# A change to a kernel

A Trainium2 kernel in Tile for eight cores. Each change is traced through the code before it is run; then its result is given, and at the end why.

## The inputs

From the reference program:

~~~python
kernel_name = 'mk_conv_seq_d2_conv_nchw96_r2_7472c2'
~~~

The reference program's inputs, by name, type and shape, before any split over the cores:

~~~text
x: bfloat16 [8, 48, 96, 96]
L0_conv_w_f: bfloat16 [192, 96, 3, 3]
L0_conv_b_f: bfloat16 [192]
L0_conv_w_b: bfloat16 [192, 96, 3, 3]
L0_conv_b_b: bfloat16 [192]
L0_conv_w_proj: bfloat16 [48, 96]
L0_conv_gamma: bfloat16 [48]
L0_conv_beta: bfloat16 [48]
L1_conv_w_pw1: bfloat16 [288, 48]
L1_conv_bn1_g: bfloat16 [288]
L1_conv_bn1_b: bfloat16 [288]
L1_conv_bn1_m: bfloat16 [288]
L1_conv_bn1_v: bfloat16 [288]
L1_conv_w_dw: bfloat16 [288, 1, 3, 3]
L1_conv_bnd_g: bfloat16 [288]
L1_conv_bnd_b: bfloat16 [288]
L1_conv_bnd_m: bfloat16 [288]
L1_conv_bnd_v: bfloat16 [288]
L1_conv_w_pw2: bfloat16 [48, 288]
L1_conv_bn2_g: bfloat16 [48]
L1_conv_bn2_b: bfloat16 [48]
L1_conv_bn2_m: bfloat16 [48]
L1_conv_bn2_v: bfloat16 [48]
L1_conv_w_mask: bfloat16 [1, 48]
L1_conv_b_mask: bfloat16 [1]
L1_conv_w_sal: bfloat16 [288, 48]
L1_conv_b_sal: bfloat16 [288]
~~~

## The kernel

This version passes the check below.

~~~python
import concourse.bass as bass
import concourse.tile as tile
from concourse import mybir
from concourse.libnrt import PhysicalAddress, get_dma_mask_from_physical, logical_to_physical_core_id
BF = mybir.dt.bfloat16
F16 = mybir.dt.float16
F32 = mybir.dt.float32
ACTF = mybir.ActivationFunctionType
ALU = mybir.AluOpType
AX = mybir.AxisListType
N_CORES = 8
C = 48
H = 96
W = 96
WP = W + 2
HID = 288
KC = 3
CK = HID // KC
NPAIR = H // 2
NP1 = NPAIR + 1
NG = 9
GC = 16
BIG = 1.0e30
TOPK = 144
def input_shard_spec():
    return {"x": (("core_a", "core_b", "hbm"), None, None, None)}
def kernel(tc, ins, outs):
    nc = tc.nc
    out = outs[0]
    ins = {k: v[:] for k, v in ins.items()}
    out = out[:]
    x = ins["x"][0]
    from contextlib import ExitStack
    with ExitStack() as es:
        const = es.enter_context(tc.sbuf_pool(name="const", bufs=1))
        big = es.enter_context(tc.sbuf_pool(name="big", bufs=1))
        EL = 24 * 5 * W
        ebuf = [big.tile([128, EL], BF, name=f"ebuf{c}") for c in range(2)]
        ebuf += [big.tile([128, max(24 * n * W, n // 2 * NP1 * W)], BF, name=f"ebuft{n}") for n in (3, 2, 1)]
        xs = ebuf[0][:, 0:H * WP].rearrange("p (a b) -> p a b", b=WP)
        hs = ebuf[1][:, 0:H * WP].bitcast(F16).rearrange("p (a b) -> p a b", b=WP)
        Y = big.tile([128, NP1, W], F32, name="Y")
        X1 = big.tile([128, NP1, WP], F16, name="X1")
        XP = ebuf[3][:, 0:NP1 * W].rearrange("p (a b) -> p a b", b=W)
        Wx = const.tile([128, 3, 4, 128], BF, name="Wx")
        Wh = const.tile([128, 3, 4, 128], BF, name="Wh")
        ident = const.tile([128, 128], BF, name="ident")
        identh = const.tile([128, 128], F16, name="identh")
        ones = const.tile([128, 128], BF, name="ones")
        wraw = []
        wrs = ExitStack()
        wrp = wrs.enter_context(tc.sbuf_pool(name="wrp", bufs=1))
        for d, nm in enumerate(("L0_conv_w_f", "L0_conv_w_b")):
            t = wrp.tile([96, 2, 96, 9], BF, name=f"wraw{d}")
            for g in range(2):
                eng = nc.sync if g == 0 else nc.scalar
                eng.dma_start(out=t[:, g], in_=ins[nm][g * 96:(g + 1) * 96].rearrange("o i a b -> o i (a b)"))
            wraw.append(t)
        nc.vector.memset(ones[:], 1.0)
        prime = const.tile([128, 1], F16, name="prime")
        nc.scalar.activation(prime[:], ones[:, 0:1], ACTF.Sigmoid)
        nc.gpsimd.affine_select(out=ident[:], in_=ones[:], pattern=[[-1, 128]],
                                compare_op=ALU.is_equal, fill=0.0, base=0, channel_multiplier=1)
        CH = ((0, 4), (4, 16), (16, 40), (40, 96))
        def xprep(eng, t0, t1):
            for p0 in (32, 96):
                eng.memset(xs[p0:p0 + 32, t0:t1, :], 1.0)
            eng.memset(xs[:, t0:t1, 0:1], 0.0)
            eng.memset(xs[:, t0:t1, WP - 1:WP], 0.0)
        def xload(t0, t1):
            nc.sync.dma_start(out=xs[0:C, t0:t1, 1:W + 1], in_=x[:, t0:t1, :])
            eng = nc.scalar if t0 < 16 else nc.sync
            eng.dma_start(out=xs[64:64 + C, t0:t1, 1:W + 1], in_=x[:, ::-1, :][:, t0:t1, :])
        xprep(nc.vector, *CH[0])
        xload(*CH[0])
        nc.vector.memset(Wx[:], 0.0)
        for d, nm in enumerate(("L0_conv_b_f", "L0_conv_b_b")):
            eng = nc.sync if d == 0 else nc.scalar
            eng.dma_start(out=Wx[48:49, 1, :, d * 64:d * 64 + C],
                          in_=ins[nm].rearrange("(o g c) -> o g c", o=1, g=4))
        nc.gpsimd.memset(Wh[:], 0.0)
        nc.gpsimd.memset(hs[:, :, 0:1], 0.0)
        nc.gpsimd.memset(hs[:, :, WP - 1:WP], 0.0)
        nc.vector.tensor_copy(identh[:], ident[:])
        for ch in CH[1:]:
            xprep(nc.vector if ch[0] == 4 else nc.gpsimd, *ch)
            xload(*ch)
        with tc.psum_pool(name="ptr", bufs=2) as ptr:
            wu = ptr.tile([128, 128], F32, name="wu", tag="wu")
            for _ in range(34):
                nc.tensor.matmul(wu[:], lhsT=ones[:], rhs=ones[:], start=True, stop=True)
            for part, dst in ((0, Wx), (1, Wh)):
                pt = ptr.tile([128, 3, 192], BF, name="pt")
                for d in range(2):
                    for k in range(3):
                        for g in range(2):
                            nc.tensor.transpose(
                                pt[d * 64:d * 64 + C, k, g * 96:(g + 1) * 96],
                                wraw[d][:, g, part * C:(part + 1) * C, 3 + k],
                                ident[0:96, 0:96])
                for d in range(2):
                    o = dst[d * 64:d * 64 + C, :, :, d * 64:d * 64 + C]
                    i = pt[d * 64:d * 64 + C].rearrange("p k (g c) -> p k g c", g=4)
                    if d == 0 or part == 1:
                        nc.vector.tensor_copy(o, i)
                    else:
                        nc.scalar.copy(o, i)
        wrs.close()
        gpool = es.enter_context(tc.sbuf_pool(name="gpool", bufs=2))
        stats = const.tile([128, NPAIR, 6], F32, name="stats")
        PL = const.tile([128, 4, 128], BF, name="PL")
        prm = const.tile([CK, 8, KC], BF, name="prm")
        w1r = const.tile([CK, KC, 48], BF, name="w1r")
        wdr = const.tile([CK, KC, 9], BF, name="wdr")
        wsr = const.tile([CK, KC, 64], BF, name="wsr")
        w2r = const.tile([48, HID], BF, name="w2r")
        w2s = const.tile([48, HID], BF, name="w2s")
        po = const.tile([128, 6], BF, name="po")
        wm = const.tile([128, 1], BF, name="wm")
        w1s = const.tile([CK, KC, 2, 64], BF, name="w1s")
        DR = const.tile([CK, KC, 58], F16, name="DR")
        WS = const.tile([128, HID], F32, name="WS")
        L1C = const.tile([128, NG, 2, GC], BF, name="L1C")
        W2C = const.tile([96, NG, 128], F16, name="W2C")
        LW = const.tile([128, 64], BF, name="LW")
        wm2 = const.tile([128, 2], BF, name="wm2")
        T3 = const.tile([96, 96], BF, name="T3")
        PS = const.tile([128, 2, 64], F32, name="PS")
        identf = const.tile([128, 128], F32, name="identf")
        wp = const.tile([48, 96], BF, name="wp")
        mhalf = const.tile([128, KC], F32, name="mhalf")
        t2c = const.tile([128, 1], F32, name="t2c")
        gneg = const.tile([128, 1], F32, name="gneg")
        onef = const.tile([CK, 1], F32, name="onef")
        epst = const.tile([128, 2], F32, name="epst")
        Lt = const.tile([CK, KC, HID], BF, name="Lt")
        iof = const.tile([CK, NG, 8, GC], BF, name="iof")
        ioi = const.tile([CK, NG * GC], mybir.dt.int32, name="ioi")
        BM = const.tile([128, 3, 3, 2], F16, name="BM")
        DEL = const.tile([128, GC], F16, name="DEL")
        em = const.tile([128, 2, 4], F32, name="em")
        e01 = const.tile([128, 2], F32, name="e01")
        R = big.tile([128, 16, 3, W], F16, name="R")
        mk = big.tile([128, 16, 3, W], BF, name="mk")
        NMt = const.tile([98, WP], F16, name="NMt")
        Mt = const.tile([96, 98], BF, name="Mt")
        Mv = const.tile([96, 2, NP1], BF, name="Mv")
        Ms = const.tile([96, 98], BF, name="Ms")
        def setup_pool():
            g = nc.gpsimd
            g.memset(ebuf[0][:, H * WP:], 0.0)
            g.memset(ebuf[1][:, H * WP:], 0.0)
            for e in ebuf[2:]:
                g.memset(e[:], 0.0)
            for t in (PL, wsr, po, wm, wm2, w1s, LW, L1C, W2C, XP, Mt, Mv):
                g.memset(t[:], 0.0)
            g.dma_start(out=wp[:], in_=ins["L0_conv_w_proj"])
            g.memset(X1[:], 0.0)
            for p0, s0 in ((32, 1), (96, 0)):
                g.memset(XP[p0:p0 + 32, s0:s0 + NPAIR, :], 1.0)
            g.dma_start(out=XP[0:C, 1:NP1, :], in_=x[:, 1::2, :])
            g.dma_start(out=XP[64:64 + C, 0:NPAIR, :], in_=x[:, 0::2, :])
            g.memset(mhalf[:], -0.5)
            g.memset(NMt[:], 1.0)
            g.memset(R[:], 0.0)
            g.memset(Lt[:], 1.0)
            g.memset(BM[:], 1.0)
            g.memset(em[:], 1.0)
            g.dma_start(out=w2r[:], in_=ins["L1_conv_w_pw2"])
            names = ("bn1_g", "bn1_b", "bn1_m", "bn1_v", "bnd_g", "bnd_b", "bnd_m", "bnd_v")
            for j, n in enumerate(names):
                g.dma_start(out=prm[:, j, :], in_=ins["L1_conv_" + n].rearrange("(k p) -> p k", p=CK),
                            allow_slow_non_contiguous=True)
            g.dma_start(out=w1r[:], in_=ins["L1_conv_w_pw1"].rearrange("(k p) c -> p k c", p=CK))
            g.dma_start(out=wsr[:, :, 0:48], in_=ins["L1_conv_w_sal"].rearrange("(k p) c -> p k c", p=CK))
            g.dma_start(out=wsr[:, :, 48:49], in_=ins["L1_conv_b_sal"].rearrange("(k p o) -> p k o", p=CK, o=1),
                        allow_slow_non_contiguous=True)
            g.dma_start(out=wdr[:], in_=ins["L1_conv_w_dw"].rearrange("(k p) o a b -> p k (o a b)", p=CK))
            for hf in range(2):
                b0 = hf * 64
                for j, n in enumerate(("L0_conv_gamma", "L0_conv_beta", "L1_conv_bn2_g", "L1_conv_bn2_b",
                                       "L1_conv_bn2_m", "L1_conv_bn2_v")):
                    g.dma_start(out=po[b0:b0 + 48, j:j + 1], in_=ins[n].rearrange("(p o) -> p o", o=1),
                                allow_slow_non_contiguous=True)
                g.dma_start(out=wm[b0:b0 + 48, :], in_=ins["L1_conv_w_mask"].rearrange("o p -> p o"),
                            allow_slow_non_contiguous=True)
                g.dma_start(out=wm[b0 + 48:b0 + 49, :], in_=ins["L1_conv_b_mask"].rearrange("(p o) -> p o", o=1))
            def fold(name, gg, b, m, v, shape):
                p, n = shape
                sd = const.tile(shape, F32, name=name + "sd")
                s = const.tile(shape, F32, name=name + "s")
                t = const.tile(shape, F32, name=name + "t")
                g.tensor_scalar(sd[:], v, 1e-5, None, op0=ALU.add)
                g.tensor_tensor(sd[:], sd[:], mhalf[0:p, 0:n], op=ALU.pow)
                g.tensor_tensor(s[:], gg, sd[:], op=ALU.mult)
                g.tensor_tensor(t[:], m, s[:], op=ALU.mult)
                g.tensor_tensor(t[:], b, t[:], op=ALU.subtract)
                return s, t
            s1, t1 = fold("f1", prm[:, 0], prm[:, 1], prm[:, 2], prm[:, 3], [CK, KC])
            sdw, tdw = fold("fd", prm[:, 4], prm[:, 5], prm[:, 6], prm[:, 7], [CK, KC])
            s2, t2 = fold("f2", po[:, 2:3], po[:, 3:4], po[:, 4:5], po[:, 5:6], [128, 1])
            for h in range(2):
                for k in range(KC):
                    g.tensor_scalar(w1s[:, k, h, 0:48], w1r[:, k, :], s1[:, k:k + 1], None, op0=ALU.mult)
                g.tensor_copy(w1s[:, :, h, 48:49], t1[:].rearrange("p (k o) -> p k o", o=1))
                g.memset(w1s[:, :, h, 49:50], -BIG)
            g.tensor_scalar(w2s[:], w2r[:], s2[0:48, :], None, op0=ALU.mult)
            g.tensor_copy(t2c[:], t2[:])
            g.memset(epst[:, 0:1], 0.0)
            g.memset(onef[:], 1.0)
            g.memset(epst[:, 1:2], 1e-5)
            g.tensor_scalar(gneg[:], po[:, 0:1], -1.0, None, op0=ALU.mult)
            for k in range(KC):
                g.tensor_scalar(DR[:, k, 0:9], wdr[:, k, :], sdw[:, k:k + 1], None, op0=ALU.mult)
            g.tensor_copy(DR[:, :, 9:10], tdw[:].rearrange("p (k o) -> p k o", o=1))
            for hf in range(2):
                b0 = hf * 64
                g.tensor_copy(LW[b0:b0 + 64, :], wm[b0:b0 + 64, :].broadcast_to([64, 64]))
                g.tensor_copy(wm2[b0:b0 + 64, hf:hf + 1], wm[b0:b0 + 64, :])
            g.tensor_copy(identf[:], ident[:])
            for hf in range(2):
                b0 = hf * 64
                for j in range(2):
                    g.tensor_scalar(PS[b0:b0 + 64, j, :], identf[b0:b0 + 64, b0:b0 + 64], 1.0 / 16, None, op0=ALU.mult)
            for sg_, b in ((1, 1), (-1, 1)):
                src = ones[0:96, 0:96] if sg_ == 1 else T3[:]
                g.affine_select(out=T3[:], in_=src, pattern=[[sg_, 96]], compare_op=ALU.is_ge, fill=0.0, base=b,
                                channel_multiplier=-sg_)
            for k in range(KC):
                g.affine_select(out=Lt[:, k, :], in_=Lt[:, k, :], pattern=[[-1, HID]], compare_op=ALU.is_ge, fill=0.0,
                                base=CK * k - 1, channel_multiplier=1)
            g.iota(ioi[:], pattern=[[1, NG * GC]], base=0, channel_multiplier=0)
            g.tensor_copy(iof[:], ioi[:].rearrange("p (g o c) -> p g o c", o=1, c=GC).broadcast_to([CK, NG, 8, GC]))
            g.affine_select(out=BM[:], in_=BM[:], pattern=[[-16, 3], [-16, 3], [-48, 2]], compare_op=ALU.is_ge, fill=0.0, base=0,
                            channel_multiplier=1)
            g.affine_select(out=BM[:], in_=BM[:], pattern=[[16, 3], [16, 3], [48, 2]], compare_op=ALU.is_ge, fill=0.0, base=15,
                            channel_multiplier=-1)
            g.affine_select(out=em[:], in_=em[:], pattern=[[-16, 2], [-32, 4]], compare_op=ALU.is_ge, fill=0.0, base=0,
                            channel_multiplier=1)
            g.affine_select(out=em[:], in_=em[:], pattern=[[16, 2], [32, 4]], compare_op=ALU.is_ge, fill=0.0, base=15,
                            channel_multiplier=-1)
            g.tensor_tensor(e01[:], em[:, :, 0], em[:, :, 1], op=ALU.add)
            g.tensor_tensor(e01[:], e01[:], em[:, :, 2], op=ALU.add)
            g.tensor_tensor(e01[:], e01[:], em[:, :, 3], op=ALU.add)
            g.tensor_tensor(DEL[:], ident[:, 0:GC], ident[:, GC:2 * GC], op=ALU.add)
            for r in range(2, 8):
                g.tensor_tensor(DEL[:], DEL[:], ident[:, r * GC:(r + 1) * GC], op=ALU.add)
        setup_pool()
        xps = const.tile([128, 2], F32, name="xps")
        with tc.psum_pool(name="pg", bufs=1) as pg, tc.psum_pool(name="pc", bufs=2) as pcp, \
                tc.psum_pool(name="py", bufs=2) as pyp, \
                tc.manual_schedule(engines={mybir.EngineType.PE, mybir.EngineType.Activation, mybir.EngineType.DVE}):
            def bg_proj():
                pt = pyp.tile([128, 2, 48], BF, name="ptl", tag="y")
                nc.tensor.transpose(pt[0:48, 0, :], wp[:, 0:48], ident[0:48, 0:48])
                nc.tensor.transpose(pt[64:112, 0, :], wp[:, 48:96], ident[0:48, 0:48])
                for j in range(2):
                    nc.vector.tensor_copy(PL[0:48, 2 * j, 64 * j:64 * j + 48], pt[0:48, 0, :])
                    nc.vector.tensor_copy(PL[64:112, 2 * j + 1, 64 * j:64 * j + 48], pt[64:112, 0, :])
            def bg_ws(hf):
                b0 = hf * 64
                def f():
                    pt = pyp.tile([128, HID], BF, name="ptr", tag="y")
                    for k in range(KC):
                        nc.tensor.transpose(pt[b0:b0 + 64, k * CK:(k + 1) * CK], wsr[:, k, :], ident[0:CK, 0:CK])
                    nc.vector.tensor_copy(WS[b0:b0 + 64, :], pt[b0:b0 + 64, :])
                return f
            def bg_w2():
                pt = pyp.tile([CK, KC, 48], BF, name="ptw", tag="y")
                for k in range(KC):
                    nc.tensor.transpose(pt[:, k, :], w2s[:, k * CK:(k + 1) * CK], ident[0:48, 0:48])
                nc.vector.tensor_copy(DR[:, :, 10:58], pt[:])
            def bg_xs(j):
                def f():
                    o = gpool.tile([128, NP1 * W // 16], BF, name="xjunk")
                    nc.vector.tensor_scalar(o[:], XP[:].rearrange("p a b -> p (a b)")[:, j * 294:(j + 1) * 294], 1.0, 0.0,
                                            op0=ALU.mult, op1=ALU.add, accum_out=xacc[:, j:j + 1])
                return f
            xacc = const.tile([128, 16], F32, name="xacc")
            bg = {45: bg_proj, 46: bg_ws(0), 47: bg_ws(1), 48: bg_w2}
            for j in range(16):
                bg[29 + j] = bg_xs(j)
            GI, GF, GG, GO = 0, 1, 2, 3
            psg = [pg.tile([128, W], F32, name=f"ps{g}") for g in range(4)]
            def xpart(t, g):
                for k in range(3):
                    nc.tensor.matmul(psg[g][:], lhsT=Wx[:, k, g, :], rhs=xs[:, t, k:k + W],
                                     start=(k == 0), stop=(t == 0 and k == 2))
            def hpart(t, g):
                if t > 0:
                    for k in range(3):
                        nc.tensor.matmul(psg[g][:], lhsT=Wh[:, k, g, :], rhs=hs[:, t - 1, k:k + W],
                                         start=False, stop=(k == 2))
            def slot(p):
                if p == 0:
                    return 64, 128, 0
                if p == NPAIR:
                    return 0, 64, 0
                return 0, 128, p
            def yproj_mm(p):
                mm = []
                if p > 0:
                    mm += [(0, 2 * p - 1), (1, H - 2 * p)]
                if p < NPAIR:
                    mm += [(2, 2 * p), (3, H - 1 - 2 * p)]
                yp = pyp.tile([128, W], F32, name="yp", tag="y")
                for i, (w, r) in enumerate(mm):
                    nc.tensor.matmul(yp[:], lhsT=PL[:, w, :], rhs=hs[:, r, 1:W + 1], start=(i == 0), stop=(i == len(mm) - 1))
                return yp
            def yproj_ev(p, yp):
                lo, hi, s = slot(p)
                nc.scalar.copy(Y[:, p, :], yp[:])
                nc.vector.bn_stats(stats[lo:hi, s, :], yp[lo:hi])
            ysched = {49: [24], 95: [47, 1]}
            for t in range(50, 94, 2):
                ysched[t + 1] = [t // 2]
                ysched[t + 2] = [NPAIR - t // 2]
            for g in (GF, GI, GG, GO):
                xpart(0, g)
            cprev = None
            for t in range(H):
                acts = {}
                for g in (GF, GI, GG, GO):
                    hpart(t, g)
                    a_ = gpool.tile([128, W], F16, name=f"a{g}")
                    nc.scalar.activation(a_[:], psg[g][:], ACTF.Tanh if g == GG else ACTF.Sigmoid)
                    acts[g] = a_
                v = gpool.tile([128, W], F16, name="v")
                u = gpool.tile([128, W], F16, name="u")
                if t > 0:
                    nc.vector.tensor_tensor(v[:], acts[GF][:], cprev[:], op=ALU.mult)
                nc.vector.tensor_tensor(u[:], acts[GI][:], acts[GG][:], op=ALU.mult)
                cn = pcp.tile([128, W], F32, name="cn")
                if t + 1 < H:
                    for g in (GF, GI):
                        xpart(t + 1, g)
                if t > 0:
                    nc.tensor.matmul(cn[:], lhsT=identh[:], rhs=v[:], start=True, stop=False)
                nc.tensor.matmul(cn[:], lhsT=identh[:], rhs=u[:], start=(t == 0), stop=True)
                if t + 1 < H:
                    for g in (GG, GO):
                        xpart(t + 1, g)
                yps = [(p, yproj_mm(p)) for p in ysched.get(t, [])]
                if t < 12:
                    for _ in range(2):
                        wu = pyp.tile([128, W], F32, name="wu2", tag="y")
                        nc.tensor.matmul(wu[:], lhsT=ones[:], rhs=ones[:, 0:W], start=True, stop=True)
                th = gpool.tile([128, W], F16, name="th")
                nc.scalar.activation(th[:], cn[:], ACTF.Tanh)
                nc.vector.tensor_tensor(hs[:, t, 1:W + 1], acts[GO][:], th[:], op=ALU.mult)
                for p, yp in yps:
                    yproj_ev(p, yp)
                cprev = cn
                if t in bg:
                    bg[t]()
            for p in (NPAIR, 0):
                yproj_ev(p, yproj_mm(p))
            nc.vector.tensor_reduce(xps[:, 0:1], xacc[:], axis=AX.X, op=ALU.add)
        NBL = (5, 4, 3, 2, 1, 1)
        BS = (0, 5, 9, 12, 14, 15)
        NCHK = len(NBL)
        MB = max(NBL)
        def x1row(row):
            return (0, (row + 1) // 2) if row % 2 else (1, row // 2)
        mv = const.tile([128, 2], F32, name="mv")
        nc.vector.bn_aggr(mv[:], stats[:].rearrange("p a b -> p (a b)"))
        mine = const.tile([128, 2], F32, name="mine")
        every = const.tile([128, 8, 2], F32, name="every")
        nc.vector.tensor_copy(mine[:, 0:1], mv[:, 0:1])
        nc.vector.scalar_tensor_tensor(mine[:, 1:2], mv[:, 0:1], mv[:, 0:1], mv[:, 1:2], op0=ALU.mult, op1=ALU.add)
        with tc.collective(replica_groups=[list(range(8))], shared_outs=[every[:]], sems=1) as cc:
            (recv,) = cc.sems
            cc.remote_dma_broadcast_einops(every[:], mine[:], remote_sem=recv, repeat="R p f -> S p R f")
            cc.wait_inc(recv, 16, acquire=[every[:]])
        tot = const.tile([128, 2], F32, name="tot")
        nc.vector.tensor_reduce(tot[:], every[:].rearrange("p r f -> p f r"), axis=AX.X, op=ALU.add)
        ms = const.tile([128, 2], F32, name="ms")
        var = const.tile([128, 1], F32, name="var")
        m2 = const.tile([128, 1], F32, name="m2")
        av = const.tile([128, 1], F32, name="av")
        bv = const.tile([128, 1], F32, name="bv")
        r16 = ebuf[2][:, 0:NP1 * W].bitcast(F16).rearrange("p (a b) -> p a b", b=W)
        psx = const.tile([128, 6], F32, name="psx")
        prep = const.tile([128, 128], F32, name="prep")
        pool_s = const.tile([128, 1], F32, name="pool_s")
        sg = const.tile([128, HID], F32, name="sg")
        scol = const.tile([CK, KC], F32, name="scol")
        junk = const.tile([CK, 6, HID], BF, name="junk")
        rk = const.tile([CK, 2, KC], F32, name="rk")
        rank = const.tile([CK, KC], F32, name="rank")
        Sel = const.tile([CK, KC, NG, 8, GC], F16, name="Sel")
        W9 = const.tile([128, NG, 10], F16, name="W9")
        tdb = const.tile([128, NG], F32, name="tdb")
        Wt = const.tile([128, 3, NG, 3, 6], F16, name="Wt")
        D = const.tile([128, NG, 3, 6, GC], F16, name="D")
        tdb2 = const.tile([128, NG], F32, name="tdb2")
        vsel = const.tile([CK, KC], F32, name="vsel")
        vsum = const.tile([CK, 1], F32, name="vsum")
        nsel = const.tile([1, 1], mybir.dt.int32, name="nsel")
        Yv = Y[:].rearrange("p a b -> p (a b)").bitcast(F16)
        class MainSet:
            pass
        class TieSet:
            pass
        MS, TS = MainSet, TieSet
        MS.Sel, MS.L1C, MS.W2C, MS.W9, MS.tdb, MS.Wt, MS.D = Sel[:], L1C[:], W2C[:], W9[:], tdb[:], Wt[:], D[:]
        TS.L1C = Yv[:, 0:32].bitcast(BF).rearrange("p (g h c) -> p g h c", g=1, h=2)
        TS.W2C = Yv[0:96, 32:160].rearrange("p (g c) -> p g c", g=1)
        TS.W9 = Yv[:, 160:170].rearrange("p (g c) -> p g c", g=1)
        TS.Wt = Yv[:, 170:224].rearrange("p (a g b c) -> p a g b c", a=3, g=1, b=3)
        TS.D = Yv[:, 224:512].rearrange("p (g d r c) -> p g d r c", g=1, d=3, r=6)
        TS.Sel = Yv[0:CK, 512:896].rearrange("p (k g r c) -> p k g r c", k=KC, g=1, r=8)
        TS.tdb = tdb2[:]
        def dwband(S, g):
            nc.vector.tensor_tensor(
                S.D[:, g].rearrange("p d r c -> p (d r) c"),
                S.Wt[:, 0, g].rearrange("p d (r o) -> p (d r) o", o=1).broadcast_to([128, 18, GC]),
                DEL[:].rearrange("p (o c) -> p o c", o=1).broadcast_to([128, 18, GC]), op=ALU.mult)
        def weights_mm(S):
            ng = NG if S is MS else 1
            S.g1 = pz.tile([128, ng, GC], F32, name="g1", tag="b5" if S is MS else "b0")
            S.gA = pz.tile([128, min(ng, 5), 58], F32, name="gA", tag="b6" if S is MS else "b1")
            for k in range(KC):
                nc.tensor.matmul(S.g1[:], lhsT=w1s[:, k].rearrange("p a b -> p (a b)"),
                                 rhs=S.Sel[:, k, :, 0, :], start=(k == 0), stop=(k == KC - 1))
            for h in range(2):
                nc.scalar.copy(S.L1C[64 * h:64 * h + 64, :, h, :], S.g1[64 * h:64 * h + 64])
            band_mm(S, 0, min(ng, 5))
        def band_mm(S, l, h):
            for g in range(l, h):
                o = S.gA[:, g, :] if g < 5 else S.gB[:, g - 5, :]
                for k in range(KC):
                    lt = S.Sel[:, k, g].rearrange("p r c -> p (r c)")
                    nc.tensor.matmul(o, lhsT=lt, rhs=DR[:, k, :], start=(k == 0), stop=(k == KC - 1))
        def weights_ev(S, l, h):
            gt, n = (S.gB if l > 0 else S.gA), h - l
            nc.vector.tensor_copy(S.W9[:, l:h, :], gt[:, :, 0:10])
            nc.scalar.copy(S.tdb[:, l:h], gt[:, :, 9])
            nc.scalar.activation(S.W2C[:, l:h, 64:112], gt[0:96, :, 10:58], ACTF.Copy, scale=e01[0:96, 1:2])
            nc.scalar.activation(S.W2C[:, l:h, 0:48], gt[0:96, :, 10:58], ACTF.Copy, scale=e01[0:96, 0:1])
            for dy in range(3):
                nc.vector.tensor_tensor(
                    S.Wt[:, dy, l:h],
                    S.W9[:, l:h, dy * 3:dy * 3 + 3].rearrange("p g (d o) -> p g d o", o=1).broadcast_to([128, n, 3, 6]),
                    BM[:, dy].rearrange("p m e -> p (m e)").rearrange("p (a b r) -> p a b r", a=1, b=1)
                    .broadcast_to([128, n, 3, 6]), op=ALU.mult)
            nc.vector.tensor_tensor(S.Wt[:, 0, l:h], S.Wt[:, 0, l:h], S.Wt[:, 1, l:h], op=ALU.add)
            nc.vector.tensor_tensor(S.Wt[:, 0, l:h], S.Wt[:, 0, l:h], S.Wt[:, 2, l:h], op=ALU.add)
        pz = es.enter_context(tc.psum_pool(name="pz", bufs=1))
        hp = es.enter_context(tc.sbuf_pool(name="hp", bufs=4))
        mp = es.enter_context(tc.sbuf_pool(name="mp", bufs=2))
        evs = []
        for c, n in enumerate(NBL):
            e, l = (ebuf[c], 0) if c < 5 else (ebuf[1], 24 * NBL[1] * W)
            evs.append(e[:, l:l + 24 * n * W].rearrange("p (r f) -> p r f", r=N_CORES))
        ET = mybir.EngineType
        with tc.manual_schedule(engines={ET.PE, ET.Activation, ET.DVE}):
            def keep_warm(k, tag="b7"):
                t = pz.tile([128, 512], F32, name="warm", tag=tag)
                for _ in range(k):
                    nc.tensor.matmul(t[:], lhsT=ones[:], rhs=Wx[:].rearrange("p a b c -> p (a b c)")[:, 0:512],
                                     start=True, stop=True)
            keep_warm(7)
            pst = pz.tile([128, 2], F32, name="pst", tag="b0")
            nc.tensor.matmul(pst[:], lhsT=PS[:].rearrange("p a b -> p (a b)"), rhs=tot[:], start=True, stop=True)
            keep_warm(10)
            nc.vector.tensor_tensor(ms[:], pst[:], epst[:], op=ALU.add)
            nc.vector.scalar_tensor_tensor(var[:], ms[:, 0:1], ms[:, 0:1], ms[:, 1:2], op0=ALU.mult, op1=ALU.subtract)
            nc.vector.tensor_scalar(var[:], var[:], -1.0, 1e-5, op0=ALU.mult, op1=ALU.max)
            nc.gpsimd.tensor_tensor(var[:], var[:], mhalf[:, 0:1], op=ALU.pow)
            nc.vector.tensor_tensor(m2[:], gneg[:], var[:], op=ALU.mult)
            nc.vector.tensor_tensor(av[:], po[:, 0:1], var[:], op=ALU.mult)
            nc.vector.scalar_tensor_tensor(bv[:], ms[:, 0:1], m2[:], po[:, 1:2], op0=ALU.mult, op1=ALU.add)
            ml = pz.tile([96, NP1, 2], F32, name="ml", tag="b1")
            CHX = ((0, 1), (48, 49), (1, 14), (14, 25), (25, 36))
            LX = (36, 48)
            def mlmm(l, h):
                for p in range(l, h):
                    nc.tensor.matmul(ml[:, p, :], lhsT=X1[:, p, 1:W + 1], rhs=wm2[:], start=True, stop=True)
            def x1add(l, h):
                nc.vector.tensor_tensor(X1[:, l:h, 1:W + 1], r16[:, l:h, :], XP[:, l:h, :], op=ALU.add)
            rl = r16[:, LX[0]:LX[1], :]
            nc.vector.tensor_scalar(rl, Y[:, LX[0]:LX[1], :], av[:], bv[:], op0=ALU.mult, op1=ALU.add)
            for c, (l, h) in enumerate(CHX):
                nc.scalar.activation(r16[:, l:h, :], Y[:, l:h, :], ACTF.Relu, bias=bv[:], scale=av[:],
                                     accum_out=psx[:, c:c + 1])
                if c == len(CHX) - 1:
                    break
                x1add(l, h)
                if c == 1:
                    nc.vector.memset(psx[0:64, 0:1], 0.0)
                    nc.vector.memset(psx[64:128, 1:2], 0.0)
                    nc.vector.tensor_scalar(rl, rl, 0.0, 0.0, op0=ALU.max, op1=ALU.add, accum_out=psx[:, 5:6])
                mlmm(l, h)
                if c in (0, 2, 3):
                    keep_warm((6, 0, 1, 1)[c])
                if c == 2:
                    x1add(*LX)
            nc.vector.tensor_reduce(pool_s[:], psx[:], axis=AX.X, op=ALU.add)
            nc.vector.tensor_tensor(pool_s[:], pool_s[:], xps[:, 0:1], op=ALU.add)
            nc.vector.tensor_scalar(prep[:], pool_s[:].broadcast_to([128, 128]), 1.0 / (H * W), None, op0=ALU.mult)
            zp = pz.tile([128, HID], F32, name="zp", tag="b5")
            nc.tensor.matmul(zp[:], lhsT=prep[:], rhs=WS[:], start=True, stop=True)
            nc.scalar.activation(sg[:], zp[:], ACTF.Sigmoid)
            x1add(*CHX[-1])
            def lgmm(i):
                c, m = divmod(i, 3)
                b0, n = 5 * c, min(5, 16 - 5 * c)
                lg = pz.tile([128, 5, W], F32, name="lg", tag=("b3", "b4", "b6", "b7")[i % 4] if i < 8 else ("b3", "b4")[i % 2])
                for hf in range(2):
                    sh, sl = x1row(6 * b0 + 3 * hf + m)
                    nc.tensor.matmul(lg[64 * hf:64 * hf + 64, 0:n], lhsT=LW[64 * sh:64 * sh + 49, :],
                                     rhs=X1[64 * sh:64 * sh + 49, sl:sl + 3 * n - 2:3, 1:W + 1], start=True, stop=True,
                                     tile_position=(64 * sh, 64 * hf))
                nc.scalar.copy(mk[:, b0:b0 + n, m, :], lg[:, 0:n])
            keep_warm(1)
            lgmm(0)
            sc = pz.tile([CK, KC, 128], F32, name="sc", tag="b2")
            for k in range(KC):
                nc.tensor.transpose(sc[:, k, :], sg[:, k * CK:(k + 1) * CK], identf[:])
            mlmm(*LX)
            lgmm(1)
            mlmm(*CHX[-1])
            for i in range(2, 5):
                lgmm(i)
            keep_warm(3, "b2")
            nc.vector.tensor_copy(scol[:], sc[:, :, 0])
            def count_gt(k):
                nc.vector.tensor_scalar(junk[:, k], sg[0:CK, :], scol[:, k:k + 1], 0.0, op0=ALU.is_gt, op1=ALU.add,
                                        accum_out=rk[:, 0, k:k + 1])
            def count_eq(k):
                nc.vector.scalar_tensor_tensor(junk[:, 3 + k], sg[0:CK, :], scol[:, k:k + 1], Lt[:, k, :], op0=ALU.is_equal,
                                               op1=ALU.mult, accum_out=rk[:, 1, k:k + 1])
            for k in range(KC):
                count_gt(k)
                if k < 2:
                    count_eq(k)
            nc.vector.tensor_scalar(Mt[:, 1:97], ml[:].rearrange("p a b -> p (a b)")[:, 1:97], 0.0, None, op0=ALU.is_ge)
            nc.gpsimd.tensor_tensor(Ms[:, 1:97], Mt[:, 0:96], Mt[:, 1:97], op=ALU.add)
            nc.gpsimd.tensor_tensor(Mv[:, 0, 1:NP1], Ms[:, 2:97:2], Mt[:, 3:98:2], op=ALU.add)
            nc.gpsimd.tensor_tensor(Mv[:, 1, 0:NPAIR], Ms[:, 1:96:2], Mt[:, 2:97:2], op=ALU.add)
            count_eq(2)
            for i in range(5, 8):
                lgmm(i)
            nm = pz.tile([98, W], F32, name="nm", tag="b0")
            nc.tensor.matmul(nm[:], lhsT=Mv[:].rearrange("w h p -> w (h p)"), rhs=T3[:], start=True, stop=True)
            nc.vector.tensor_tensor(rank[:], rk[:, 0], rk[:, 1], op=ALU.add)
            ns = pz.tile([1, 1], F32, name="ns", tag="b1")
            for k in range(KC):
                nc.vector.tensor_scalar(Sel[:, k], iof[:], rank[:, k:k + 1], None, op0=ALU.is_equal)
                if k == 1:
                    nc.vector.tensor_scalar(NMt[:, 1:W + 1], nm[:], 0.5, None, op0=ALU.is_lt)
                    nc.sync.dma_start(out=X1[49:50, :, :], in_=NMt[0:49, :])
                    nc.sync.dma_start(out=X1[113:114, :, :], in_=NMt[49:98, :])
                if k == 0:
                    nc.vector.tensor_scalar(vsel[:], rk[:, 0], TOPK - 0.5, 0.0, op0=ALU.is_lt, op1=ALU.add, accum_out=vsum[:])
                    nc.tensor.matmul(ns[:], lhsT=vsum[:], rhs=onef[:], start=True, stop=True)
            nc.vector.tensor_copy(nsel[:], ns[:])
            for hf in range(2):
                for m in range(3):
                    sh, sl = x1row(3 * hf + m)
                    nc.sync.dma_start(out=R[64 * hf:64 * hf + C, :, m, :], in_=X1[64 * sh:64 * sh + C, sl:sl + 46:3, 1:W + 1])
        def pw1(S, i, eng=None):
            c, g = divmod(i, NG) if S is MS else (i, 0)
            n = NBL[c]
            p = pz.tile([128, MB, WP], F32, name="p1", tag=("b0", "b1", "b7")[i % 3] if S is MS else "b0")
            for m in range(4):
                l = 3 * BS[c] + m
                nc.tensor.matmul(p[32 * m:32 * m + 32, 0:n], lhsT=S.L1C[:, g].rearrange("p a b -> p (a b)"),
                                 rhs=X1[:, l:l + 3 * (n - 1) + 1:3, :], start=True, stop=True, tile_position=(0, 32 * m))
            hh = hp.tile([128, MB, WP], BF, name="hh", tag="hh" if S is MS else "hht", bufs=2 * P if S is MS else 2)
            if eng is not None:
                eng.activation(hh[:, 0:n], p[:, 0:n], ACTF.Relu)
            else:
                nc.vector.tensor_scalar(hh[:, 0:n], p[:, 0:n], 0.0, None, op0=ALU.max)
            return hh
        def dw(S, i, hh):
            c, g = divmod(i, NG) if S is MS else (i, 0)
            n = NBL[c]
            p = pz.tile([96, MB, W], F32, name="pd", tag=("b2", "b3")[i % 2] if S is MS else "b1")
            for dx in range(3):
                nc.tensor.matmul(p[:, 0:n], lhsT=S.D[:, g, dx].rearrange("p r c -> p (r c)"), rhs=hh[:, 0:n, dx:dx + W],
                                 start=(dx == 0), stop=(dx == 2))
            gt = hp.tile([96, MB, W], BF, name="gt", bufs=2 * P)
            nc.scalar.activation(gt[:, 0:n], p[:, 0:n], ACTF.Relu, bias=S.tdb[0:96, g:g + 1])
            return gt
        pos = {}
        def pw2(S, i, gt):
            c, g = divmod(i, NG) if S is MS else (i, 0)
            n = NBL[c]
            if g == 0:
                pos[c] = [pz.tile([128, MB, W], F32, name=f"po{m}", tag=("b4", "b5", "b6")[m] if S is MS else f"b{2 + m}")
                          for m in range(3)]
            for m in range(3):
                nc.tensor.matmul(pos[c][m][:, 0:n], lhsT=S.W2C[32 * m:32 * m + 32, g, :], rhs=gt[32 * m:32 * m + 32, 0:n],
                                 start=(g == 0), stop=(S is TS or g == NG - 1),
                                 tile_position=(32 * m, 0))
            if g == 4 and S is MS:
                mc = mk[:, BS[c]:BS[c] + n]
                nc.vector.tensor_scalar(mc, mc, 0.0, None, op0=ALU.is_ge)
            if S is TS or g == NG - 1:
                z = mp.tile([128, MB, 3, W], F16, name="z")
                if S is TS:
                    for m in range(3):
                        nc.scalar.copy(z[:, 0:n, m, :], pos[c][m][:, 0:n])
                    nc.vector.scalar_tensor_tensor(z[:, 0:n], mk[:, BS[c]:BS[c] + n], 0.0, z[:, 0:n], op0=ALU.is_ge,
                                                   op1=ALU.mult)
                    Rc = R[:, BS[c]:BS[c] + n]
                    nc.vector.tensor_tensor(Rc, Rc, z[:, 0:n], op=ALU.add)
                    return None
                for m in range(2):
                    nc.scalar.activation(z[:, 0:n, m, :], pos[c][m][:, 0:n], ACTF.Identity, bias=t2c[:])
                nc.vector.scalar_tensor_tensor(z[:, 0:n, 2, :], pos[c][2][:, 0:n], t2c[:], mk[:, BS[c]:BS[c] + n, 2, :],
                                               op0=ALU.add, op1=ALU.mult)
                ob = mp.tile([128, MB if n > 3 else 3, 3, W], BF, name="ob" if n > 3 else "obs", bufs=2 if n > 3 else 4)
                nc.vector.tensor_tensor(z[:, 0:n, 0:2], z[:, 0:n, 0:2], mk[:, BS[c]:BS[c] + n, 0:2], op=ALU.mult)
                nc.vector.tensor_tensor(ob[:, 0:n], z[:, 0:n], R[:, BS[c]:BS[c] + n], op=ALU.add)
                for hf in range(2):
                    nc.sync.dma_start(
                        out=out[0, :, 6 * BS[c]:6 * BS[c] + 6 * n, :].rearrange("c (a b m) w -> b c a (m w)", b=2, m=3)[hf],
                        in_=ob[64 * hf:64 * hf + 48, 0:n].rearrange("p a b w -> p a (b w)"))
                return c, ob[:, 0:n].rearrange("p a b w -> p (a b w)")
            return None
        def send(c, ob):
            ev = evs[c]
            rv = cc.sems[c]
            for arm in tc.SwitchCoreId([mybir.EngineType.Pool], n=256):
                rank = arm.logical % N_CORES
                base = arm.logical - rank
                phys = [logical_to_physical_core_id(base + r, arm.node_id_4, trn_type="TRN2") for r in range(N_CORES)]
                masks = [get_dma_mask_from_physical(p, phys[0]) for p in phys]
                pa = PhysicalAddress.from_phys(phys[0])
                if rank == 0:
                    if c == 0:
                        cc.wait_entry_barrier(synchronizes=[])
                    cc.wait_inc(rv, 2 * sum(bin(m).count("1") for m in masks[1:]), acquire=[ev])
                else:
                    for b0 in (0, 64):
                        cc.remote_dma(ev[b0:b0 + 48, rank, :], ob[b0:b0 + 48], remote_sem=rv, pid=pa.pnc,
                                      routing_id=pa.rid, dma_engine_mask=masks[rank])
            for n in range(NBL[c]):
                for hf in range(2):
                    r = 6 * (BS[c] + n) + 3 * hf
                    nc.sync.dma_start(
                        out=out[1:N_CORES, :, r:r + 3, :].rearrange("b c m w -> c b (m w)"),
                        in_=ev[64 * hf:64 * hf + 48, 1:N_CORES, 3 * W * n:3 * W * (n + 1)])
        N = NCHK * NG
        P = 3
        def step(S, j, st):
            sent = None
            nxt = range(j, min(j + P, N)) if j < N else ()
            hh = [pw1(S, i) for i in nxt]
            for g in range(j + P, min(j + 2 * P, NG)):
                dwband(S, g)
            gts = [dw(S, i, h) for i, h in st.get("hh", ())]
            for i, gt in st.get("g", ()):
                sent = pw2(S, i, gt) or sent
            st["g"] = [(i, gt) for (i, _), gt in zip(st.get("hh", ()), gts)]
            st["hh"] = list(zip(nxt, hh))
            return sent
        def start(S):
            hh = [pw1(S, i, nc.scalar) for i in range(P)]
            S.gB = pz.tile([128, 4, 58], F32, name="gB", tag="b4")
            band_mm(S, 5, NG)
            weights_ev(S, 0, 5)
            for g in range(P):
                dwband(S, g)
            return {"hh": list(zip(range(P), hh))}
        def start2(S):
            weights_ev(S, 5, NG)
            for g in range(P, 2 * P):
                dwband(S, g)
        with tc.manual_schedule(engines={ET.PE, ET.Activation, ET.DVE}):
            weights_mm(MS)
            keep_warm(4, "b0")
            for i in range(8, 12):
                lgmm(i)
            nreg = nc.values_load(nsel[0:1, 0:1], min_val=0, max_val=HID)
            with tc.If(nreg > TOPK):
                nc.vector.tensor_scalar(rank[:], rank[:], -float(TOPK), None, op0=ALU.add)
                nc.vector.memset(TS.L1C, 0.0)
                nc.vector.memset(TS.W2C, 0.0)
                with tc.For_i(0, NG, 1):
                    for k in range(KC):
                        nc.vector.tensor_scalar(TS.Sel[:, k], iof[:, 0:1], rank[:, k:k + 1], vsel[:, k:k + 1],
                                                op0=ALU.is_equal, op1=ALU.mult)
                    nc.vector.tensor_scalar(rank[:], rank[:], -float(GC), None, op0=ALU.add)
                    weights_mm(TS)
                    weights_ev(TS, 0, 1)
                    dwband(TS, 0)
                    for c in range(NCHK):
                        pw2(TS, c, dw(TS, c, pw1(TS, c)))
            st = start(MS)
        with tc.collective(replica_groups=[list(range(N_CORES))], shared_outs=evs, sems=NCHK) as cc:
            todo = list(range(P, N + 2 * P, P))
            while todo:
                sent = None
                with tc.manual_schedule(engines={ET.PE, ET.Activation, ET.DVE}):
                    if todo[0] == P:
                        start2(MS)
                    while todo and sent is None:
                        sent = step(MS, todo.pop(0), st)
                send(*sent)
~~~

## The check

Each version is built for the chip and then run in the instruction-level simulator with its race detector on. The run must end, and the outputs must be finite and agree with the reference within bounds. A version can fail by a data race, a semaphore race, a deadlock, NaN or inf, wrong values, a read of memory that it has not written, or a refusal by the build. The simulator fills memory that was never written with NaN and refuses most reads of bytes that still belong to an earlier tile. Tile gives a tile its slot at its first write; tiles of one tag take their slots in the order in which the code first writes them, while other ready work may be reordered; a deadlock over slots is found when the kernel is built.

## Change 1, to the kernel above

~~~diff
--- before.py
+++ after.py
@@ -503,16 +503,27 @@
             nc.tensor.matmul(zp[:], lhsT=prep[:], rhs=WS[:], start=True, stop=True)
             nc.scalar.activation(sg[:], zp[:], ACTF.Sigmoid)
             x1add(*CHX[-1])
+            def lg_pair(o, b0, n, m):
+                for hf in range(2):
+                    sh, sl = x1row(6 * b0 + 3 * hf + m)
+                    nc.tensor.matmul(o[64 * hf:64 * hf + 64], lhsT=LW[64 * sh:64 * sh + 49, :],
+                                     rhs=X1[64 * sh:64 * sh + 49, sl:sl + 3 * n - 2:3, 1:W + 1], start=True, stop=True,
+                                     tile_position=(64 * sh, 64 * hf))
             def lgmm(i):
                 c, m = divmod(i, 3)
-                b0, n = 5 * c, min(5, 16 - 5 * c)
-                lg = pz.tile([128, 5, W], F32, name="lg", tag=("b3", "b4", "b6", "b7")[i % 4] if i < 8 else ("b3", "b4")[i % 2])
-                for hf in range(2):
-                    sh, sl = x1row(6 * b0 + 3 * hf + m)
-                    nc.tensor.matmul(lg[64 * hf:64 * hf + 64, 0:n], lhsT=LW[64 * sh:64 * sh + 49, :],
-                                     rhs=X1[64 * sh:64 * sh + 49, sl:sl + 3 * n - 2:3, 1:W + 1], start=True, stop=True,
-                                     tile_position=(64 * sh, 64 * hf))
-                nc.scalar.copy(mk[:, b0:b0 + n, m, :], lg[:, 0:n])
+                lg = pz.tile([128, 5, W], F32, name="lg", tag=("b3", "b4", "b6", "b7")[i % 4])
+                lg_pair(lg, 5 * c, 5, m)
+                nc.scalar.copy(mk[:, 5 * c:5 * c + 5, m, :], lg[:])
+            def lg_late(tags):
+                la = pz.tile([128, 3, W], F32, name="la", tag=tags[0])
+                for m in range(3):
+                    lg_pair(la[:, m:m + 1], 15, 1, m)
+                lb = pz.tile([128, 5, W], F32, name="lb", tag=tags[1])
+                lg_pair(lb, 10, 5, 2)
+                return la, lb
+            def lg_late_ev(la, lb):
+                nc.vector.tensor_copy(mk[:, 15], la[:])
+                nc.vector.tensor_copy(mk[:, 10:15, 2, :], lb[:])
             keep_warm(1)
             lgmm(0)
             sc = pz.tile([CK, KC, 128], F32, name="sc", tag="b2")
@@ -660,11 +671,13 @@
             return sent
         def start(S):
             hh = [pw1(S, i, nc.scalar) for i in range(P)]
+            ll = lg_late(("b3", "b5"))
             S.gB = pz.tile([128, 4, 58], F32, name="gB", tag="b4")
             band_mm(S, 5, NG)
             weights_ev(S, 0, 5)
             for g in range(P):
                 dwband(S, g)
+            lg_late_ev(*ll)
             return {"hh": list(zip(range(P), hh))}
         def start2(S):
             weights_ev(S, 5, NG)
@@ -672,12 +685,11 @@
                 dwband(S, g)
         with tc.manual_schedule(engines={ET.PE, ET.Activation, ET.DVE}):
             weights_mm(MS)
-            keep_warm(4, "b0")
-            for i in range(8, 12):
-                lgmm(i)
+            keep_warm(1, "b0")
             nreg = nc.values_load(nsel[0:1, 0:1], min_val=0, max_val=HID)
             with tc.If(nreg > TOPK):
                 nc.vector.tensor_scalar(rank[:], rank[:], -float(TOPK), None, op0=ALU.add)
+                lg_late_ev(*lg_late(("b0", "b1")))
                 nc.vector.memset(TS.L1C, 0.0)
                 nc.vector.memset(TS.W2C, 0.0)
                 with tc.For_i(0, NG, 1):
~~~

### Trace

1. Hunks in order.
 a. `lg_pair(o, b0, n, m)` takes over the two matmuls of the old `lgmm`. It writes `o[64*hf:64*hf+64]` with `tile_position=(64 * sh, 64 * hf)`.
 b. `lgmm(i)` becomes fixed at five blocks, on tags b3, b4, b6, b7.
 c. `lg_late(tags)` makes `la` [128,3,96] F32 and `lb` [128,5,96] F32, each in one tag. `lg_late_ev` copies both into `mk` on the Vector engine.
 d. `start` calls `lg_late(("b3", "b5"))` after three `pw1`, and `lg_late_ev` after `dwband`.
 e. `keep_warm(4, "b0")` becomes 1, and `lgmm(8..11)` goes.
 f. The `If` gains a late pair on b0, b1.

2. Coverage of `mk`. The old i=8 gives divmod (2,2): blocks 10..14, m=2. The old i=9, 10, 11 give c=3, b0=15, n=1, m=0..2. The new `lb` covers 10..14 with m=2, and `la` covers block 15 with m=0..2. The remaining `lgmm` calls use i=0..7, so c is at most 2 and 5*c+5 at most 15; five blocks are always right. No element of `mk` is lost or written in the wrong place.

3. Shapes. `la[:, m:m+1]` cut to 64 partitions is [64,1,96]. With n=1 the rhs slice is `sl:sl+1:3`, one row of 96. The last row is 6*15+3+2=95, which gives (0,48), and X1 has NP1=49 rows, so the index is legal. `la` is 3*96*4=1152 bytes and `lb` 1920 bytes, each within a 2048-byte bank. The copy `mk[:, 15]` is [128,3,96], matching `la[:]`. The Vector engine may read PSUM and write bf16 to SBUF. These are legal.

4. Slots in `start`. b3 was last held by `lgmm(4)`, whose ScalarE copy is already issued. b5 held `zp` and then `g1`, whose readers are the two `nc.scalar.copy` into L1C. gB takes b4, last held by `lgmm(5)`. The later users are `dw(1)` on b3 and `pos[0][1]` on b5; they wait for `lg_late_ev`. Could this form a cycle? In Vector order `lg_late_ev` follows `weights_ev(S, 0, 5)` and three `dwband`, which need gA and L1C-side data. The matmuls for gA precede in PE order. No Vector instruction ahead of `lg_late_ev` needs a `dw` result, so no cycle appears.

5. Time of the `mk` reads. In the main set `mk` is first thresholded for chunk 0 at g=4, long after `start`; Tile orders it on the writes. In the tie branch, `pw2(TS, ...)` reads `mk` for all blocks, and `lg_late_ev(*lg_late(("b0", "b1")))` stands before the loop. `start` rewrites the same raw logits after the branch. Both paths have written bytes. The rhs reads partitions 0..48 or 64..112 of X1, so the row-49 and row-113 DMAs do not touch it.

6. Several `start=True` matmuls in one bank. Does the second clear the first's result? The Trainium skill, on PSUM, states that `first_mm` clears written-bits and not data. Nothing accumulates in `la`, so all three column ranges keep their values. `ml` has the same form without harm.

7. The tile positions in `la`, one by one, with b0=15, so the rows start at 90. `x1row` gives sh=1 for an even row and sh=0 for an odd one.
 m=0: hf 0 is row 90, position (64,0); hf 1 is row 93, position (0,64).
 m=1: hf 0 is row 91, position (0,0); hf 1 is row 94, position (64,64).
 m=2: hf 0 is row 92, position (64,0); hf 1 is row 95, position (0,64).
 All six write the single bank of `la`.

8. Question: can two of these write one bank and quadrant at once from different row tiles? Partitions 0..63 of the bank are written from row tile 64 (m=0), then row tile 0 (m=1), then row tile 64 (m=2). Partitions 64..127 get row tiles 0, 64, 0. The six matmuls stand back to back on PE with no reader between, and K=49 sits within a 64-row tile each time. The PSUM page of the Trainium skill says that different row tiles may not access one PSUM bank at the same time, that software must keep them apart, and that two TensorE writes from different row tiles of one tiling mode into one bank × quadrant raise the collision. The TensorE page says that matmuls in disjoint tiles run concurrently, starting about 4 ns apart. Their in-order start and end does not keep their writes apart.

9. Does Tile order them? For two TensorE instructions on one tile it relies on queue order, which is enough except across row tiles. No manual dependency or other instruction is printed between the m iterations. Only one matmul lies between (64,0) and (0,0), and it runs in (0,64), another subarray. Each matmul streams 96 columns, far longer than the start spacing. The suspicion stays open.

10. Comparison with the old lines. The old i=9, 10, 11 each had a tile of their own, on b4, b3, b4, with a ScalarE copy before a bank was used again; within one tile the two row tiles went to different quadrants. `lb` keeps that form: (64,0) and (0,64) for row 62 and row 65, disjoint quadrants. `pw2` gives each row tile 32*m its own bank. The separation by bank is what `la` loses.

11. The tie branch repeats `la` in b0, with the same six positions. `keep_warm(1, "b0")` only shortens filler matmuls, and its bank passes on by Tile's release. Neither adds another fault.

12. Weighing. Coverage, shapes, slots and the read order close. The one open fault is the bank of `la`: on the main path, each run of `start` issues consecutive matmuls from row tiles 64 and 0 into the same quadrants with nothing ordering them. It does not depend on data. The forecast is a PSUM bank conflict, reported as a race, before any wrong value would be compared.

Verdict before the run: it fails with a data race (chance of passing: 10 in 100).

### Result

The version failed with a data race.

~~~text
concourse.bass_interp.WorkerRaceCondition: Worker process crashed during simulation: 1 (exit code 1), 2 (exit code 1), 3 (exit code 1), 4 (exit code 1), 5 (exit code 1), 6 (exit code 1), 7 (exit code 1), 8 (exit code 1)
Worker 1 raised bass_rust.PsumBankConflict: PSUM bank conflict (core 0): PE WRITE(la_5373) and the earlier PE WRITE(la_5373) both use PSUM bank 4, partitions 0-31, and nothing orders them: the earlier instruction is PE instruction #5796 and engine PE is only synchronized with PE instructions through #5770. PSUM collision: two Tensor Engine matmuls from different row tiles (stationary operands at SBUF partitions 64 and 0, tiling mode 64x64) write the same PSUM bank quadrant (partitions 0-63 and 0-63) without ordering. The PE array runs different row tiles of one tiling mode concurrently; on trn [cut]
Prior Instruction I-5374 :  PE Matmult wait:S[Activation_88]>=575 out=[dt.float32@la_5373_set:[[288, 64], [1, 96]]] in=[dt.float16@X1_106_set+311739:[[4802, 49], [1, 96]], dt.bfloat16@LW_244_set+4096:[[64, 49], [1, 64]]] start_tensor_calc=True stop_tensor_calc=True tile_size=(64, 64) tile_position=(64, 0) ldweights=False  layer=timed_kernel
Current Instruction I-5376 :  PE Matmult out=[dt.float32@la_5373_set+96:[[288, 64], [1, 96]]] in=[dt.float16@X1_106_set+4509:[[4802, 49], [1, 96]], dt.bfloat16@LW_244_set:[[64, 49], [1, 64]]] start_tensor_calc=True stop_tensor_calc=True tile_size=(64, 64) tile_position=(0, 0) ldweights=False  layer=timed_kernel
Prior Instruction Traceback:
File "kernel.py", line 705, in kernel
st = start(MS)
File "kernel.py", line 674, in start
ll = lg_late(("b3", "b5"))
File "kernel.py", line 520, in lg_late
lg_pair(la[:, m:m + 1], 15, 1, m)
File "kernel.py", line 509, in lg_pair
E
~~~

## Trying a fix

Steps 7, 8 and 9 found it: in `la_5373`, I-5374 (`tile_position=(64, 0)`, m=0) and I-5376 (`(0, 0)`, m=1) share bank 4, partitions 0-63. The m=1 pair needs its own bank, in `start` and in the `If`.

~~~diff
--- before.py
+++ after.py
@@ -516,12 +516,15 @@
                 nc.scalar.copy(mk[:, 5 * c:5 * c + 5, m, :], lg[:])
             def lg_late(tags):
-                la = pz.tile([128, 3, W], F32, name="la", tag=tags[0])
-                for m in range(3):
-                    lg_pair(la[:, m:m + 1], 15, 1, m)
+                la = pz.tile([128, 2, W], F32, name="la", tag=tags[0])
+                for m in (0, 2):
+                    lg_pair(la[:, m // 2:m // 2 + 1], 15, 1, m)
                 lb = pz.tile([128, 5, W], F32, name="lb", tag=tags[1])
                 lg_pair(lb, 10, 5, 2)
-                return la, lb
-            def lg_late_ev(la, lb):
-                nc.vector.tensor_copy(mk[:, 15], la[:])
+                lm = pz.tile([128, 1, W], F32, name="lm", tag=tags[2])
+                lg_pair(lm, 15, 1, 1)
+                return la, lb, lm
+            def lg_late_ev(la, lb, lm):
+                nc.vector.tensor_copy(mk[:, 15, 0:3:2, :], la[:])
+                nc.vector.tensor_copy(mk[:, 15:16, 1, :], lm[:])
                 nc.vector.tensor_copy(mk[:, 10:15, 2, :], lb[:])
             keep_warm(1)
@@ -672,5 +675,5 @@
         def start(S):
             hh = [pw1(S, i, nc.scalar) for i in range(P)]
-            ll = lg_late(("b3", "b5"))
+            ll = lg_late(("b3", "b5", "b2"))
             S.gB = pz.tile([128, 4, 58], F32, name="gB", tag="b4")
             band_mm(S, 5, NG)
@@ -690,5 +693,5 @@
             with tc.If(nreg > TOPK):
                 nc.vector.tensor_scalar(rank[:], rank[:], -float(TOPK), None, op0=ALU.add)
-                lg_late_ev(*lg_late(("b0", "b1")))
+                lg_late_ev(*lg_late(("b0", "b1", "b2")))
                 nc.vector.memset(TS.L1C, 0.0)
                 nc.vector.memset(TS.W2C, 0.0)
~~~

Rows 90 and 92 use row tile 64 for partitions 0-63, rows 93 and 95 row tile 0 for 64-127, so each quadrant of `la` sees one row tile; `lm` holds rows 91 and 94. Bank b2 last held `keep_warm(3, "b2")`; its next users, `dw` of i=0 and the tie branch's `po0`, wait for the Vector copies, which need no later result. The remaining risk is a second conflict so far hidden, or the stepped slice of `mk`; both look small. Chance of passing: 88 in 100.

The patched version passed the check.

The pass confirms that the patch cures the fault: `lm` gives rows 91 and 94 a bank of their own, with the late logits still gathered in `start`; the patched version was not run on a chip. It occupies b2 and adds one Vector copy, and `dw` of i=0 now waits for that copy. The `If` was mended through the same helper, but no run tested that hunk alone. "Bank b2 last held `keep_warm(3, "b2")`" is false before `start` in code order: there `po0` of the tie branch held it last.

## Why change 1 failed

The rule is on the Trainium skill's PSUM page: TensorE writes from different row tiles of one tiling mode may not be in one bank × quadrant at the same time, and software must order them; queue order does not. Before the change, each m had its own tile, and a ScalarE copy stood before a bank's next use. A chip would be harmed: that page measured error 1004 at four or more fp32 columns per matmul, and each write here has 96.

The trace in hindsight. The forecast was right, by the right cause. Steps 7 to 9 decided it: the six tile positions, then the missing order between row tiles. The run settles the suspicion that step 9 left open. Step 11's fault in the tie branch is the same one on b0; the printed traceback is in `start`, which fits a branch not taken on that core, and the patched version covers both call sites. Step 4 is wrong in two details that do not change the outcome: `pw2(TS, ...)` in the tie branch takes b3 and b4 after `lgmm(4)` and `lgmm(5)` and before `start`, so in code order those two are not the last holders; and neither `weights_ev(S, 0, 5)` nor `dwband` reads L1C.

To carry over. When small row-tiled matmuls that had a PSUM tile each are gathered into one, list row tile and output quadrant for each, and check that no bank × quadrant gets two row tiles of one tiling mode without a wait or an explicit drain between them.
